# A change to a kernel

A Trainium2 kernel in Tile. Each change is traced through the code before it is run; then its result is given, and at the end why.

## The kernel

This version passes the check below.

~~~python
import heapq
import math
from contextlib import ExitStack
import numpy as np
import concourse.bass as bass
import concourse.tile as tile
from concourse import mybir
from concourse._compat import with_exitstack
from concourse.masks import make_identity
F32 = mybir.dt.float32
I32 = mybir.dt.int32
I16 = mybir.dt.int16
AF = mybir.ActivationFunctionType
ALU = mybir.AluOpType
AX = mybir.AxisListType
PSUM = bass.MemoryType.PSUM
DRAM = bass.MemoryType.DRAM
P = 128
HOP = 512
H, DH = 8, 64
NF = 256
LUT = 4096
NC4 = HOP // P
EPS = 1e-5
SHARE = dict(rows=5.0, copy=2.5, norm=11.0, turn=0.7, rotary=4.2, scores=6.4, exps=1.5, head=3.5,
             pair=0.8, gate=3.5, silu=0.8, group=7.0, affine=5.0)
TIMES = dict(rows=3, copy=5, norm=2, turn=4, rotary=4, scores=4, exps=1, head=8, pair=4, gate=1,
             silu=1, group=1, affine=1)
WHOLE = sum(SHARE[k] * TIMES[k] for k in SHARE)
RING = 8
UNITS = 32
SLOT = 24
HALF = SLOT // 2
STARTS = (0, 2, 4, *range(6, 35))
AFF = -999.8
SLACK, PATIENT, QUICK = 800.0, 18000, (2, 32)
FROM, TO, LEAD, NARROW = -900.0, -899.0, 8.0, 2
NT = 3
TWO_PI32 = float(np.float32(2.0 * np.pi))
ANG = TWO_PI32 / LUT
PI32 = TWO_PI32 / 2.0
TO_IDX = float(np.float32(LUT / (2.0 * np.pi)))
RSQRT_SEED = 0x5F3759DF
DMA_NS = 500.0
class Plan:
    WAIT = 300.0
    LAND = 2500.0
    OWN = 0.8
    def __init__(self):
        self.ops = []
        self.other = {}
        self.wait = []
        self.slack = self.WAIT
    def add(self, key, eng, dur, fn, r=(), w=(), other=None):
        if other:
            self.other[len(self.ops)] = other
        self.wait.append(self.slack)
        self.ops.append((key, eng, dur, fn, tuple(r), tuple(w)))
    def named(self, name):
        return {x for o in self.ops for x in (*o[4], *o[5]) if x[0] == name}
    def lend(self, t, e, at, free, ready, coming):
        if ready["ACT"] or free["ACT"] > t or (coming["ACT"] and coming["ACT"][0][0] <= t):
            return None
        while coming["DVE"] and coming["DVE"][0][0] <= t:
            _, i = heapq.heappop(coming["DVE"])
            heapq.heappush(ready["DVE"], (self.ops[i][0], i))
        held = sorted(ready["DVE"])[int(free["DVE"] <= t):]
        for o in sorted((o for o in held if o[1] in self.other),
                        key=lambda o: (self.other[o[1]][0] > self.ops[o[1]][2], o)):
            if True:
                start = max(free["ACT"], at[o[1]])
                if coming["ACT"] and coming["ACT"][0][0] < start + self.OWN * self.other[o[1]][0]:
                    continue
                ready["DVE"].remove(o)
                heapq.heapify(ready["DVE"])
                return o[1], start
        return None
    def emit(self):
        ops = self.ops
        after = [[] for _ in ops]
        count = [0] * len(ops)
        writer, readers = {}, {}
        for i, (_, _, _, _, r, w) in enumerate(ops):
            before = set()
            for x in r:
                if x in writer:
                    before.add(writer[x])
            for x in w:
                if x in writer:
                    before.add(writer[x])
                before.update(readers.get(x, ()))
            before.discard(i)
            for b in before:
                after[b].append(i)
            count[i] = len(before)
            for x in r:
                readers.setdefault(x, []).append(i)
            for x in w:
                writer[x] = i
                readers[x] = []
        at = [0.0] * len(ops)
        free, ready, coming = {}, {}, {}
        for _, eng, _, _, _, _ in ops:
            free.setdefault(eng, 0.0)
            ready.setdefault(eng, [])
            coming.setdefault(eng, [])
        for i, n in enumerate(count):
            if n == 0:
                heapq.heappush(coming[ops[i][1]], (0.0, i))
        left = len(ops)
        while left:
            best = None
            for e in free:
                if ready[e]:
                    t = free[e]
                elif coming[e]:
                    t = max(free[e], coming[e][0][0])
                else:
                    continue
                if best is None or t < best[0]:
                    best = (t, e)
            t, e = best
            lent = self.lend(t, e, at, free, ready, coming)
            if lent:
                i, t = lent
                e = "ACT"
                dur, fn = self.other[i]
            else:
                while coming[e] and coming[e][0][0] <= t:
                    _, i = heapq.heappop(coming[e])
                    heapq.heappush(ready[e], (ops[i][0], i))
                _, i = heapq.heappop(ready[e])
                _, _, dur, fn, _, _ = ops[i]
            fn()
            free[e] = t + dur
            end = t + dur + (self.LAND if e == "SP" else 0.0)
            left -= 1
            for j in after[i]:
                same = ops[j][1] == e and e != "SP"
                at[j] = max(at[j], end + (0.0 if same else self.wait[i]))
                count[j] -= 1
                if count[j] == 0:
                    heapq.heappush(coming[ops[j][1]], (at[j], j))
        return max(free.values())
@with_exitstack
def tile_audio_tower(ctx: ExitStack, tc: tile.TileContext, t: dict, out: bass.AP):
    nc = tc.nc
    n_seq, S = t["frames"].shape[0], t["frames"].shape[3]
    STEP = (S - 1) // NT
    N = S - STEP * (NT - 1)
    assert STEP + 1 == N <= P
    ROW0 = [i * STEP for i in range(NT)]
    N_X, N_IX, N_TRIG, N_HOT, N_PA = 2, 5, 5, 4, 4
    const = ctx.enter_context(tc.tile_pool(name="const", bufs=1))
    psum = ctx.enter_context(tc.tile_pool(name="psum", bufs=1, space=PSUM))
    dram = ctx.enter_context(tc.tile_pool(name="dram", bufs=1, space=DRAM))
    ident = const.tile([P, P], F32, name="ident")
    make_identity(nc, ident)
    xT_d = dram.tile([P, NC4, n_seq * S], F32, name="xT_d")
    sums_d = dram.tile([NF // UNITS, 2, n_seq, UNITS, S], F32, name="sums_d")
    f_d = dram.tile([NF // UNITS, P, 2, NC4, UNITS], F32, name="f_d")
    wv_d = dram.tile([NC4, P, HOP], F32, name="wv_d")
    h_d = dram.tile([n_seq, S, HOP], F32, name="h_d")
    class Buffers:
        def __init__(self, name, pool, psum, n_rows=2):
            self.name = name
            self.n_ring = 0
            self.n_rows = n_rows
            self.rows_of = [(name, "h", g) for g in range(H // 2)]
            self.probs = [(name, "prob", a) for a in range(H)]
            def sb(key, *shape):
                return pool.tile([P, *shape], F32, name=f"{name}_{key}")
            self.ring = [sb(f"ring{i}", HOP) for i in range(n_rows)]
            self.u = sb("u", NC4, S)
            self.dec = [
                self.u[:, 2 * i : 2 * i + 2, :].rearrange("p c s -> p (c s)")[
                    :, : STEP * (NT - 1) + S] for i in range(2)]
            self.qk = [self.u[:, 2 * i : 2 * i + 2, :] for i in range(2)]
            self.h = sb("h", NT, HOP)
            flat = self.h.rearrange("p i d -> p (i d)")
            self.v = flat.rearrange("p (g j d) -> p j g d", g=NC4, j=NT)
            self.yT = flat.rearrange("p (g s) -> p g s", g=NC4)[:, :, :S]
            self.xnT = sb("xnT", NC4, S)
            self.prob = sb("prob", H, NT, S)
            wide = self.prob.rearrange("p a b s -> p (a b s)")
            self.wide = wide
            self.table, self.turn = (
                wide[:, a * NT * S : a * NT * S + 4 * S].rearrange("p (i s) -> p i s", s=S)
                for a in (H - 4, H - 2))
            self.raw = wide[:, H * NT * S - 2 * S :].rearrange("p (i s) -> p i s", s=S)
            self.room = self.probs[:3]
            self.hres = wide[:, : NT * HOP].rearrange("p (i d) -> p i d", d=HOP)
            self.sqT = wide[:, : NC4 * S].rearrange("p (c s) -> p c s", s=S)
            k = NC4 * S
            self.rT = wide[:H, k : k + S]
            self.of_head = wide[:, k + S : k + S + NC4 * H].rearrange("p (c h) -> p c h", h=H)
            k += S + NC4 * H
            self.head_w = wide[:H, k : k + NC4 * P].rearrange("p (c d) -> p c d", d=P)
            self.mx = [sb(f"mx{i}", 2) for i in range(2)]
            for key in ("sm", "gv", "gr", "gu"):
                setattr(self, key, sb(key, NT, H))
            self.st = sb("st", NT, nc.vector.BN_STATS_DIM)
            self.mv = sb("mv", NT, 2)
            for key in ("lv", "lr", "lu"):
                setattr(self, key, sb(key, NT))
            self.W = psum.tile([P, 4, 512], F32, name=f"{name}_W")
            self.sets = [self]
        def k(self, key, *i):
            return (self.name, key, *i)
        def banks(self, *i):
            return [self.k("W", x) for x in i]
        def every(self, key, n):
            return [self.k(key, x) for x in range(n)]
        def load(self, plan, key, src, r=()):
            i = self.n_ring % self.n_rows
            self.n_ring += 1
            plan.add(key, "SP", DMA_NS, lambda: nc.sync.dma_start(self.ring[i], src), r,
                     (self.k("ring", i),))
            return i
    def copy(plan, key, eng, n, dst, src, r, w):
        if eng == "ACT":
            plan.add(key, eng, 220 + 0.833 * n, lambda: nc.scalar.copy(dst, src), r, w)
        else:
            plan.add(key, eng, 160 + 1.042 * n, lambda: nc.vector.tensor_copy(dst, src), r, w,
                     (220 + 0.833 * n, lambda: nc.scalar.copy(dst, src)))
    def rsqrt(plan, key, val, r, u, kv, kr, ku, early):
        def seed():
            nc.vector.tensor_scalar(
                u.bitcast(I32), val.bitcast(I32), 1, None, ALU.logical_shift_right
            )
            nc.vector.tensor_scalar(
                r.bitcast(I32), u.bitcast(I32), -1.0, float(RSQRT_SEED), ALU.mult, ALU.add
            )
        def newton():
            for _ in range(3):
                nc.vector.scalar_tensor_tensor(u, r, -0.5, r, ALU.mult, ALU.mult)
                nc.vector.tensor_tensor(u, u, val, ALU.mult)
                nc.vector.scalar_tensor_tensor(r, u, 1.5, r, ALU.add, ALU.mult)
        def patient():
            for _ in range(3):
                nc.gpsimd.tensor_tensor(u, r, r, ALU.mult)
                nc.gpsimd.tensor_tensor(u, u, val, ALU.mult)
                nc.gpsimd.tensor_scalar(u, u, -0.5, 1.5, ALU.mult, ALU.add)
                nc.gpsimd.tensor_tensor(r, r, u, ALU.mult)
        plan.add(key, "DVE", 400, seed, (kv,), (kr, ku))
        if early:
            plan.add(key, "DVE", 1600, newton, (kv,), (kr, ku))
        else:
            plan.add(key, "POOL", PATIENT, patient, (kv,), (kr, ku))
    def layernorm(plan, key, x, early):
        for i in range(NT):
            def stats(i=i):
                nc.vector.bn_stats(x.st[:N, i, :], x.h[:N, i, :])
                nc.vector.bn_aggr(x.mv[:N, i, :], x.st[:N, i, :])
            plan.add(key, "DVE", 850, stats, x.rows_of, (x.k("mv", i),))
        plan.add(
            key, "DVE", 200,
            lambda: nc.vector.tensor_scalar(x.lv[:N], x.mv[:N, :, 1], 1.0, EPS, ALU.mult, ALU.add),
            x.every("mv", NT), (x.k("lv"),),
        )
        rsqrt(plan, key, x.lv[:N], x.lr[:N], x.lu[:N], x.k("lv"), x.k("lr"), x.k("lu"),
              early)
        for i in range(NT):
            plan.add(
                key, "DVE", 490,
                lambda i=i: nc.vector.tensor_scalar(
                    x.h[:N, i, :], x.h[:N, i, :], x.mv[:N, i, 0:1], x.lr[:N, i : i + 1],
                    ALU.subtract, ALU.mult,
                ),
                (x.k("mv", i), x.k("lr")), x.rows_of,
            )
    def transposed(plan, key, x):
        for c in range(NC4):
            def go(c=c):
                for i in range(NT):
                    nc.tensor.transpose(
                        x.W[:, c, ROW0[i] : ROW0[i] + N], x.h[:N, i, c * P : (c + 1) * P],
                        ident[:N, :N],
                    )
            plan.add(key, "PE", 400, go, x.rows_of, x.banks(c))
    def rows(plan, key, x, lhsT, src, r, order=range(NT), src_r=(), banks=(0, 1, 2)):
        for c in range(NC4):
            k = x.load(plan, key, src[c], src_r)
            for to, i in zip(banks, order):
                plan.add(
                    key, "PE", 970,
                    lambda c=c, i=i, k=k, to=to: nc.tensor.matmul(
                        x.W[:N, to, :], lhsT[:, c, ROW0[i] : ROW0[i] + N], x.ring[k],
                        start=(c == 0), stop=(c == NC4 - 1)
                    ),
                    (*r, x.k("ring", k)), x.banks(to),
                )
    def columns(plan, key, x, bank, src, y=None):
        y = y or x
        k = x.load(plan, key, src)
        w = x.ring[k].rearrange("p (c n) -> p c n", n=P)
        for c in range(NC4):
            plan.add(
                key, "PE", 600,
                lambda c=c: nc.tensor.matmul(y.W[:, bank, :S], w[:, c, :], x.xnT[:, c, :],
                                             start=(c == 0), stop=(c == NC4 - 1)),
                (x.k("xnT"), x.k("ring", k)), y.banks(bank),
            )
    def attention(plan, keys, sq, x, eng, swap_m=None, early=False, quick=False):
        done = [0.0]
        plan.slack = plan.WAIT if early else SLACK
        def step(stage=None):
            if stage:
                done[0] += SHARE[stage]
            return keys(done[0] / WHOLE)
        def residual(key, load):
            for i in range(NT):
                f0 = 1 if i and not load else 0
                d, s = h_d[sq, ROW0[i] + f0 : ROW0[i] + N, :], x.h[f0:N, i, :]
                if load:
                    plan.add(key, "SP", DMA_NS, lambda d=d, s=s: nc.sync.dma_start(s, d),
                             (("h_d", sq),), x.rows_of)
                else:
                    plan.add(key, "SP", DMA_NS, lambda d=d, s=s: nc.sync.dma_start(d, s),
                             x.rows_of, (("h_d", sq),))
        hs, probs, room, us = x.rows_of, x.probs, x.room, x.every("u", 2)
        W3 = x.W[:N, :NT, :]
        plan.add(step(), "SP", DMA_NS, lambda: nc.sync.dma_start(x.u, t["frames"][sq]), (), us)
        rows(plan, step("rows"), x, x.u, t["dct"], us)
        copy(plan, step("copy"), eng, NT * HOP, x.h[:N], W3, x.banks(0, 1, 2), hs)
        residual(step(), False)
        layernorm(plan, step("norm"), x, early or quick)
        transposed(plan, step("turn"), x)
        copy(plan, step("copy"), eng, NC4 * S, x.xnT, x.W[:, :, :S], x.banks(0, 1, 2, 3), (x.k("xnT"),))
        rows(plan, step("rows"), x, x.xnT, wv_d, (x.k("xnT"),), range(NT - 1, -1, -1),
             ("wv_d",))
        copy(plan, step("copy"), eng, NT * HOP, x.v[:N], W3.rearrange("n j (g d) -> n j g d", d=P),
             x.banks(0, 1, 2), hs)
        plan.add(step(), "POOL", 4000, lambda: nc.gpsimd.memset(x.v[0:1, : NT - 1], 0.0), (), hs)
        plan.add(step(), "SP", DMA_NS, lambda: nc.sync.dma_start(x.table, t["turn_qk"]),
                 (), probs[-4:-2])
        def rotary(g):
            key = step("rotary")
            y = x.sets[g % len(x.sets)]
            qk, kq = x.qk[g % 2], x.k("u", g % 2)
            columns(plan, key, x, 0, t["wq"][g], y)
            columns(plan, key, x, 1, t["wk"][g], y)
            if swap_m is None:
                columns(plan, key, x, 2, t["wq_s"][g], y)
                columns(plan, key, x, 3, t["wk_s"][g], y)
            else:
                copy(plan, key, eng, 2 * S, x.raw, y.W[:, 0:2, :S], y.banks(0, 1), probs[-1:])
                for i in range(2):
                    plan.add(key, "PE", 600,
                             lambda i=i: nc.tensor.matmul(y.W[:, 2 + i, :S], swap_m, x.raw[:, i, :],
                                                          start=True, stop=True),
                             probs[-1:], y.banks(2 + i))
            plan.add(key, "DVE", 1500,
                     lambda: nc.vector.tensor_tensor(x.turn, y.W[:, :, :S], x.table, ALU.mult),
                     (*probs[-4:-2], *y.banks(0, 1, 2, 3)), probs[-2:])
            plan.add(key, "DVE", 870,
                     lambda: nc.vector.tensor_tensor(
                         qk, x.turn[:, 0:2], x.turn[:, 2:4], ALU.add),
                     probs[-2:], (kq,))
        def scores(g):
            key = step("scores")
            qk, kq = x.qk[g % 2], x.k("u", g % 2)
            for i in range(NT):
                z = (g * NT + i) % (2 * len(x.sets))
                b, y = z % 2 * 2, x.sets[z // 2]
                m, km = x.mx[(g * NT + i) % 2], x.k("mx", (g * NT + i) % 2)
                def go(i=i, b=b, y=y):
                    for a in range(2):
                        nc.tensor.matmul(
                            y.W[:N, b + a, :S], qk[a * DH : a * DH + DH, 0, ROW0[i] : ROW0[i] + N],
                            qk[a * DH : a * DH + DH, 1, :], start=True, stop=True)
                plan.add(key, "PE", 690, go, (kq,), y.banks(b, b + 1))
                plan.add(key, "DVE", 800,
                         lambda b=b, m=m, y=y: nc.vector.tensor_reduce(
                             m[:N], y.W[:N, b : b + 2, :S], AX.X, ALU.max),
                         y.banks(b, b + 1), (km,))
                plan.add(key, "DVE", 810,
                         lambda i=i, b=b, m=m, y=y: nc.vector.tensor_tensor(
                             x.prob[:N, 2 * g : 2 * g + 2, i, :], y.W[:N, b : b + 2, :S],
                             m[:N].unsqueeze(2).to_broadcast((N, 2, S)), ALU.subtract),
                         (km, *y.banks(b, b + 1)), probs[2 * g : 2 * g + 2])
        for half in range(2):
            for g in (2 * half, 2 * half + 1):
                rotary(g)
            for g in (2 * half, 2 * half + 1):
                scores(g)
        key = step("exps")
        for a0 in (0, H // 2):
            def exps(a0=a0):
                if eng == "DVE":
                    nc.scalar.activation(x.prob[:N, a0 : a0 + H // 2], x.prob[:N, a0 : a0 + H // 2],
                                         AF.Exp)
                for a in range(a0, a0 + H // 2):
                    for i in range(NT if eng == "ACT" else 0):
                        nc.scalar.activation(x.prob[:N, a, i, :], x.prob[:N, a, i, :], AF.Exp,
                                             accum_out=x.sm[:N, i, a : a + 1])
                if a0:
                    nc.scalar.activation(x.lu[:1, 0:1], x.lu[:1, 0:1], AF.Silu)
            plan.add(-1e9 if a0 else key, "ACT", 1400 + (7700 if eng == "ACT" else 3350), exps,
                     probs[a0 : a0 + H // 2] if early else probs if not a0 else (),
                     [*probs[a0 : a0 + H // 2], x.k("sm", a0), x.k("lu")])
        if eng == "DVE":
            for a in range(0, H, 2):
                plan.add(step(), "DVE", 2080,
                         lambda a=a: nc.vector.tensor_reduce(
                             x.sm[:N, :, a : a + 2].rearrange("p i h -> p h i"),
                             x.prob[:N, a : a + 2], AX.X, ALU.add),
                         probs[a : a + 2], (x.k("sm", a // 4 * 4),))
        for hd in range(H):
            key = step("head")
            a, d = hd, hd % 2
            y, y3 = x.sets[-1 - hd % len(x.sets)], x.sets[hd // 2 % len(x.sets)]
            plan.add(key, "SP", DMA_NS,
                     lambda hd=hd, d=d: nc.sync.dma_start(x.dec[d], t["decay"][hd]),
                     (), (us[d],))
            for jj in range(NT):
                j = NT - 1 - jj
                def go(a=a, jj=jj, j=j, y=y):
                    for i in range(NT):
                        nc.tensor.transpose(
                            y.W[:N, jj, ROW0[i] : ROW0[i] + N],
                            x.prob[:N, a, i, ROW0[j] : ROW0[j] + N], ident[:N, :N],
                        )
                plan.add(key, "PE", 400, go, (probs[a],), y.banks(jj))
            def decayed(a=a, d=d, y=y):
                window = x.dec[d][:N].rearrange("p (a s) -> p a s", a=1)
                w3 = bass.AP(
                    tensor=window.tensor, offset=window.offset,
                    ap=[list(window.ap[0]), [STEP, NT], [1, S]],
                )
                nc.vector.tensor_tensor(x.prob[:N, a], y.W[:N, :NT, :S], w3, ALU.mult)
            plan.add(key, "DVE", 1150, decayed, (us[d], *y.banks(0, 1, 2)),
                     (probs[a],))
            if hd % 2 == 0:
                continue
            for jj in range(NT):
                def go(g=hd // 2, jj=jj, y3=y3):
                    for b in range(2):
                        nc.tensor.matmul(
                            y3.W[b * DH : (b + 1) * DH, 3, :S],
                            x.v[:N, jj, g, b * DH : (b + 1) * DH],
                            x.prob[:N, 2 * g + b, jj, :], start=(jj == 0), stop=(jj == NT - 1))
                plan.add(key, "PE", 650, go, (*probs[hd - 1 : hd + 1], hs[hd // 2]), y3.banks(3))
            plan.add(step("pair"), "DVE", 550,
                     lambda g=hd // 2, y3=y3: nc.vector.tensor_copy(x.yT[:, g, :], y3.W[:, 3, :S]),
                     y3.banks(3), (hs[hd // 2],),
                     (450, lambda g=hd // 2, y3=y3: nc.scalar.copy(x.yT[:, g, :], y3.W[:, 3, :S])))
        key = step("gate")
        y = x.sets[-1]
        for g in range(NC4):
            columns(plan, key, x, g, t["wg"][g], y)
        plan.add(step("silu"), "ACT", 1270,
                 lambda y=y: nc.scalar.activation(x.u, y.W[:, :, :S], AF.Silu),
                 y.banks(0, 1, 2, 3), us)
        key = step("group")
        def tables():
            nc.sync.dma_start(x.of_head, t["of_head"])
            nc.sync.dma_start(x.head_w, t["head_w"])
        plan.add(key, "SP", 2 * DMA_NS, tables, (), (room[2],))
        if eng == "ACT":
            plan.add(key, "ACT", 1300,
                     lambda: nc.scalar.activation(x.sqT, x.yT, AF.Square), hs, room[:2])
        else:
            plan.add(key, "DVE", 1460,
                     lambda: nc.vector.tensor_tensor(x.sqT, x.yT, x.yT, ALU.mult), hs, room[:2],
                     (1240, lambda: nc.scalar.activation(x.sqT, x.yT, AF.Square)))
        for i in range(NT):
            def sums(i=i):
                for c in range(NC4):
                    nc.tensor.matmul(x.W[:N, 0, i * H : (i + 1) * H],
                                     x.sqT[:, c, ROW0[i] : ROW0[i] + N], x.of_head[:, c, :],
                                     start=(c == 0), stop=(c == NC4 - 1))
            plan.add(key, "PE", 820, sums, room, x.banks(0))
        def variance():
            f = lambda tl: tl[:N].rearrange("p i h -> p (i h)")
            nc.vector.scalar_tensor_tensor(f(x.gv), f(x.sm), EPS, f(x.sm), ALU.mult, ALU.mult)
            nc.vector.scalar_tensor_tensor(
                f(x.gv), x.W[:N, 0, : NT * H], 1.0 / DH, f(x.gv), ALU.mult, ALU.add)
        plan.add(key, "DVE", 480, variance, (x.k("sm", 0), x.k("sm", 4), *x.banks(0)), (x.k("gv"),))
        rsqrt(plan, key, x.gv[:N], x.gr[:N], x.gu[:N], x.k("gv"), x.k("gr"), x.k("gu"),
              early or quick)
        def factors():
            for i in range(NT):
                nc.tensor.transpose(x.W[:H, 1, ROW0[i] : ROW0[i] + N], x.gr[:N, i, :], ident[:N, :N])
        plan.add(step("turn"), "PE", 400, factors, (x.k("gr"),), x.banks(1))
        plan.add(step(), "DVE", 500,
                 lambda: nc.vector.tensor_copy(x.rT, x.W[:H, 1, :S]), x.banks(1), (room[1],))
        key = step("turn")
        for c in range(NC4):
            plan.add(key, "PE", 610,
                     lambda c=c: nc.tensor.matmul(x.W[:, c, :S], x.head_w[:, c, :], x.rT,
                                                  start=True, stop=True),
                     room[1:], x.banks(c))
        key = step("affine")
        plan.add(key, "DVE", 1460,
                 lambda: nc.vector.tensor_tensor(x.sqT, x.yT, x.W[:, :, :S], ALU.mult),
                 (*hs, *x.banks(0, 1, 2, 3)), room[:2])
        residual(step(), True)
        for c in range(NC4):
            plan.add(key, "DVE", 530,
                     lambda c=c: nc.vector.scalar_tensor_tensor(
                         x.u[:, c, :], x.sqT[:, c, :], gnb[:, c : c + 1], x.u[:, c, :],
                         ALU.add, ALU.mult),
                     room[:2], us)
        rows(plan, step("rows"), x, x.u, t["wo"], us)
        plan.add(step("copy"), "DVE", 1760,
                 lambda: nc.vector.tensor_tensor(x.h[:N], x.h[:N], W3, ALU.add),
                 x.banks(0, 1, 2), hs)
        residual(step(), False)
        layernorm(plan, step("norm"), x, early or quick)
        transposed(plan, step("turn"), x)
        key = step("copy")
        copy(plan, key, eng, NC4 * S, x.u, x.W[:, :, :S], x.banks(0, 1, 2, 3), us)
        plan.add(key, "SP", DMA_NS,
                 lambda: nc.sync.dma_start(xT_d[:, :, sq * S : (sq + 1) * S], x.u),
                 us, (("xT_d", sq),))
    def output(plan, key, sq, x, second=False):
        plan.slack = SLACK
        room, hs, sums, us = x.room, x.rows_of, x.u, x.every("u", 2)
        hres, h, order = x.hres, x.h, (0, 1, 2)
        if second:
            wide = x.wide[:, 3 * NT * S : 3 * NT * S + 2 * NT * HOP]
            hres, h = (wide[:, i * NT * HOP : (i + 1) * NT * HOP].rearrange("p (i d) -> p i d", d=HOP)
                       for i in range(2))
            sums, us, room, hs, order = x.xnT, [x.k("xnT")], x.probs[3:5], x.probs[4:7], (3, 0, 1)
        plan.add(key, "SP", 1, lambda: None, (), us)
        for b in range(NF // UNITS):
            m, r0 = b * UNITS // P, b * UNITS % P
            plan.add(key, "SP", DMA_NS,
                     lambda m=m, r0=r0, b=b: nc.sync.dma_start(
                         sums[r0 : r0 + UNITS, 2 * m : 2 * m + 2, :],
                         sums_d[b, :, sq].rearrange("k n s -> n k s")),
                     (("sums_d", sq, b), *us), (x.k("sums", sq, b),))
        for i in range(NT):
            plan.add(
                key, "SP", DMA_NS,
                lambda i=i: nc.sync.dma_start(
                    hres[:N, i, :], h_d[sq, ROW0[i] : ROW0[i] + N, :]),
                (("h_d", sq),), room,
            )
        rows(plan, key, x, sums, t["proj"],
             (*us, *(x.k("sums", sq, b) for b in range(NF // UNITS))), banks=order)
        for j, n in ((0, 3),) if not second else ((0, 1), (1, 2)):
            plan.add(key, "ACT", 220 + 427 * n,
                     lambda j=j, n=n: nc.scalar.activation(
                         h[:N, j : j + n], x.W[:N, order[j] : order[j] + n, :], AF.Silu),
                     x.banks(*order[j : j + n]), hs)
        plan.add(key, "DVE", 1760,
                 lambda: nc.vector.tensor_tensor(h[:N], h[:N], hres[:N], ALU.add),
                 room, hs)
        for i in range(NT):
            f0 = 1 if i else 0
            plan.add(
                key, "SP", DMA_NS,
                lambda i=i, f0=f0: nc.sync.dma_start(
                    out[sq, ROW0[i] + f0 : ROW0[i] + N, :], h[f0:N, i, :]),
                hs, (("out", sq, i),),
            )
    pools = {}
    now = {}
    used = {}
    def new(name, i, shape, dt=F32, bufs=1, pool="work"):
        now[name, i] = pools[pool].tile(shape, dt, tag=name, name=name, bufs=bufs)
        return now[name, i]
    def place(name, bufs):
        used[name] = used.get(name, -1) + 1
        return used[name] % bufs
    def every(i):
        return [("ix", i, z) for z in range(SLOT)]
    def ffn_round(plan, k0, blk, ring):
        plan.slack = plan.WAIT
        r, sq0 = len(ring), ring[0]
        n_banks = -(-r // 4)
        inside = [min(4, r - 4 * bk) for bk in range(n_banks)]
        spread = {1: 4, 2: 2, 3: 1, 4: 1}
        full = SLOT if r > 1 else 4 * N_HOT
        slots, room = [[]], full
        for c in range(NC4):
            for n in range(UNITS):
                b0 = 0
                while b0 < r:
                    if not room:
                        slots.append([])
                        room = full
                    nb = min(room, r - b0)
                    slots[-1].append((n, c, b0, nb, full - room))
                    b0 += nb
                    room -= nb
        banks, hot, xs, fs = {}, {}, {}, {}
        key = k0
        for parts in slots:
            first, last = parts is slots[0], parts is slots[-1]
            L = sum(o[3] for o in parts)
            E = L * S
            for c in dict.fromkeys(o[1] for o in parts):
                if c not in xs:
                    y, fz = xs[c], fs[c] = place("xT", N_X), place("f", N_X)
                    plan.add(key - 10, "SP", DMA_NS,
                             lambda c=c, fz=fz: nc.sync.dma_start(
                                 new("f", fz, [P, 2, UNITS], bufs=N_X), f_d[blk, :, :, c, :]),
                             ("f_d",), (("f", fz),))
                    plan.add(key - 10, "SP", DMA_NS,
                             lambda c=c, y=y: nc.sync.dma_start(
                                 new("xT", y, [P, RING * S], bufs=N_X)[:, : r * S],
                                 xT_d[:, c, sq0 * S : (sq0 + r) * S]),
                             [("xT_d", sq) for sq in ring], (("xT", y),))
            for n, c in dict.fromkeys((o[0] // 4 * 4, o[1]) for o in parts):
                if (n, c) not in hot:
                    z = hot[n, c] = place("hot", N_HOT)
                    plan.add(key - 4, "SP", DMA_NS,
                             lambda n=n, c=c, z=z: nc.sync.dma_start(
                                 new("hot", z, [P, 4, 2, 32], bufs=N_HOT),
                                 t["hot"][:, c, blk * UNITS + n : blk * UNITS + n + 4]),
                             (), (("hot", z),))
            x = [place("ix", N_IX) for _ in range(2)]
            for n, c, b0, nb, at in parts:
                def index(x=x, n=n, b0=b0, nb=nb, at=at, y=xs[c], fz=fs[c]):
                    f = now["f", fz]
                    nc.vector.tensor_scalar(
                        ix[:, x[0], at * S : (at + nb) * S],
                        now["xT", y][:, b0 * S : (b0 + nb) * S],
                        f[:, 0, n : n + 1], f[:, 1, n : n + 1], ALU.mult, ALU.add)
                def index_act(x=x, n=n, b0=b0, nb=nb, at=at, y=xs[c], fz=fs[c]):
                    f = now["f", fz]
                    nc.scalar.activation(
                        ix[:, x[0], at * S : (at + nb) * S],
                        now["xT", y][:, b0 * S : (b0 + nb) * S], AF.Identity,
                        bias=f[:, 1, n : n + 1], scale=f[:, 0, n : n + 1])
                plan.add(key, "DVE", 276 + 0.521 * nb * S, index,
                         (("f", fs[c]), ("xT", xs[c])), (("ix", x[0], at),),
                         (376 + 0.834 * nb * S, index_act))
            def quarter(x=x, E=E):
                nc.vector.tensor_scalar(
                    ix[:, x[1], :E], ix[:, x[0], :E], float(LUT // 4), None, ALU.add)
            plan.add(key, "DVE", 170 + 0.26 * E, quarter, every(x[0]), every(x[1]))
            def mask(x=x, E=E):
                for i in ([slice(x[0], x[1] + 1)] if x[0] < x[1] else [slice(i, i + 1) for i in x]):
                    nc.vector.tensor_scalar(ix[:, i, :E], ix[:, i, :E], LUT - 1, LUT // 2,
                                            ALU.bitwise_and, ALU.bitwise_xor)
            plan.add(key, "DVE", 170 + 0.26 * 2 * E, mask, (), [*every(x[0]), *every(x[1])])
            for k in (1, 0):
                w = sorted(place("trig", N_TRIG) for _ in range(2))
                run = L // len(w)
                assert run * len(w) == L
                def sines(k=k, x=x, w=w, run=run, L=L):
                    if len(w) > 1:
                        o = trig[:, w[0] : w[1] + 1 : w[1] - w[0], : run * S]
                        i = ix[:, x[1 - k], : L * S].rearrange("p (h e) -> p h e", h=2)
                    else:
                        o, i = trig[:, w[0], : L * S], ix[:, x[1 - k], : L * S]
                    nc.scalar.activation(o, i, AF.Sin, bias=-PI32, scale=ANG)
                plan.add(key, "ACT", 115 + 0.8333 * E, sines, every(x[1 - k]),
                         [("trig", h) for h in w])
                if first:
                    banks[k] = [place("pa", N_PA) for _ in range(n_banks)]
                for h, z in enumerate(w):
                    mine = [(n, c, b, at + b - b0 - h * run) for n, c, b0, nb, at in parts
                            for b in range(b0, b0 + nb) if 0 <= at + b - b0 - h * run < run]
                    def go(k=k, z=z, mine=mine, first=first and h == 0):
                        if first:
                            for p in banks[k]:
                                new("pa", p, [P, 512], bufs=N_PA, pool="bank")
                        step = 4 if 1 in inside else 2
                        for some in dict.fromkeys((n // step, c) for n, c, *_ in mine):
                            for bk, p in enumerate(banks[k]):
                                q = inside[bk]
                                wide = spread[q]
                                for n, c, b, at in mine:
                                    if (n // step, c) != some or b // 4 != bk:
                                        continue
                                    g = b - 4 * bk + q * (n % wide)
                                    nc.tensor.matmul(
                                        now["pa", p][g * 32 : g * 32 + 32, :S],
                                        now["hot", hot[n // 4 * 4, c]][:, n % 4, k, :],
                                        trig[:, z, at * S : (at + 1) * S],
                                        start=(n < wide and c == 0),
                                        stop=(n >= UNITS - wide and c == NC4 - 1),
                                    )
                    plan.add(key - 1, "PE", 156 * run, go,
                             (("trig", z), *(("hot", hot[o[0] // 4 * 4, o[1]]) for o in mine)),
                             [("pa", p) for p in banks[k]])
                key += L / SLOT
                if not last:
                    continue
                for bk, p in enumerate(banks[k]):
                    q, sq = inside[bk], sq0 + 4 * bk
                    plan.add(key, "DVE", 490,
                             lambda p=p, rows=32 * q * spread[q]: nc.vector.tensor_copy(
                                 new("part", 0, [P, S])[:rows], now["pa", p][:rows, :S]),
                             (("pa", p),), ("part",),
                             (450, lambda p=p, rows=32 * q * spread[q]: nc.scalar.copy(
                                 new("part", 0, [P, S])[:rows], now["pa", p][:rows, :S])))
                    def store(k=k, q=q, sq=sq):
                        part, wide = now["part", 0], spread[q]
                        if wide == 1:
                            nc.sync.dma_start(
                                sums_d[blk, k, sq : sq + q].rearrange("q n s -> (q n) s"),
                                part[: q * 32])
                            return
                        for g in range(4):
                            b, u = g % q, g // q
                            nc.sync.dma_start(sums_d[blk, k, sq + b, u::wide],
                                              part[g * 32 + u : g * 32 + 32 : wide, :])
                    plan.add(key, "SP", DMA_NS * (4 if spread[q] > 1 else 1), store, ("part",),
                             [("sums_d", sq + b, blk) for b in range(q)])
    def load(key, *shape):
        tl = const.tile([P, *shape], F32, name=key)
        nc.sync.dma_start(tl, t[key])
        return tl
    gnb = load("gnb", NC4)
    def affine(plan, key, x):
        both = x.wide[:, : 2 * NC4 * NF]
        whole = x.wide[:, 2 * NC4 * NF : 3 * NC4 * NF].bitcast(I32)
        fs, fb = both[:, : NC4 * NF], both[:, NC4 * NF :]
        wf = x.xnT.rearrange("p c s -> p (c s)")[:, : NC4 * NF]
        probs = x.probs[:4]
        def fetch():
            for tl, key in ((fs, "fw"), (fb, "fb")):
                nc.sync.dma_start(tl.rearrange("p (c n) -> p c n", n=NF), t[key])
        plan.add(key, "SP", 2 * DMA_NS, fetch, (), probs)
        plan.add(key, "ACT", 1100, lambda: nc.scalar.activation(fs, fs, AF.Abs), (), probs)
        def go():
            nc.vector.tensor_scalar(fs, fs, 1.0, None, ALU.add)
            nc.vector.reciprocal(fs, fs)
            nc.vector.tensor_scalar(fs, fs, TO_IDX, None, ALU.mult)
            nc.vector.tensor_scalar(fb, fb, TO_IDX, None, ALU.mult)
            nc.vector.tensor_copy(whole, fb)
            nc.vector.tensor_copy(wf, whole)
            nc.vector.tensor_tensor(fb, fb, wf, ALU.subtract)
            nc.vector.tensor_scalar(whole, whole, LUT - 1, None, ALU.bitwise_and)
            nc.vector.tensor_copy(wf, whole)
            nc.vector.tensor_tensor(fb, fb, wf, ALU.add)
        plan.add(key, "DVE", 14000, go, (), [x.k("xnT"), *probs])
        def store():
            b4 = both.rearrange("p (k c n) -> p k c n", k=2, n=NF)
            for blk in range(NF // UNITS):
                nc.sync.dma_start(f_d[blk], b4[:, :, :, blk * UNITS : (blk + 1) * UNITS])
        plan.add(key, "SP", NF // UNITS * DMA_NS, store, probs, ("f_d",))
    def centre(plan, key, x):
        wide = x.wide
        w = wide[:, : NC4 * HOP].rearrange("p (c d) -> p c d", d=HOP)
        w3 = wide[:, : NC4 * HOP].rearrange("p (n e) -> p n e", e=DH)
        m = wide[:, NC4 * HOP : NC4 * HOP + NC4 * H]
        probs = x.room
        def fetch():
            for c in range(NC4):
                nc.sync.dma_start(w[:, c, :], t["wv"][c])
        plan.add(key, "SP", NC4 * DMA_NS, fetch, (), probs)
        def go():
            nc.vector.tensor_reduce(m, w3, AX.X, ALU.add)
            nc.vector.tensor_scalar(m, m, 1.0 / DH, None, ALU.mult)
            nc.vector.tensor_tensor(
                w3, w3, m.unsqueeze(2).to_broadcast((P, NC4 * H, DH)), ALU.subtract)
        plan.add(key, "DVE", 5000, go, (), probs)
        def store():
            for c in range(NC4):
                nc.sync.dma_start(wv_d[c], w[:, c, :])
        plan.add(key, "SP", NC4 * DMA_NS, store, probs, ("wv_d",))
    plan = Plan()
    inner = ExitStack()
    A = Buffers("a", const, psum)
    first = inner.enter_context(tc.tile_pool(name="early", bufs=1))
    swap_m = first.tile([P, P], F32, name="swap_m")
    for i in range(2):
        nc.vector.tensor_copy(swap_m[:, i::2], ident[:, 1 - i :: 2])
    B = Buffers("b", first,
                inner.enter_context(tc.tile_pool(name="early_psum", bufs=1, space=PSUM)), 4)
    B.sets = [B, A]
    centre(plan, -999.93, B)
    affine(plan, AFF, A)
    attention(plan, lambda x: -1000.0 + x, 0, B, "ACT", swap_m, True)
    ix = trig = None
    def swap():
        nonlocal ix, trig
        inner.close()
        pools["work"] = ctx.enter_context(tc.tile_pool(name="work", bufs=1))
        pools["bank"] = ctx.enter_context(tc.tile_pool(name="bank", bufs=1, space=PSUM))
        ix = pools["work"].tile([P, N_IX, SLOT * S], I16, name="ix")
        trig = pools["work"].tile([P, N_TRIG, HALF * S], F32, name="trig")
    plan.add(-99.0, "SP", 1, swap, (), [
        *plan.named("b"), *((z, y) for z in ("xT", "f") for y in range(N_X)), "part",
        *(("hot", z) for z in range(N_HOT)), *(("trig", z) for z in range(N_TRIG)), *(z for i in range(N_IX) for z in every(i))])
    attention(plan, lambda x: FROM + (TO - FROM) * x, 1, A, "ACT", None, True)
    life = NF // UNITS
    n_rounds = STARTS[-1] + life
    rings, key_of = [], [0.0]
    for rd in range(n_rounds):
        rings.append([q for q, st in enumerate(STARTS) if st <= rd < st + life])
        key_of.append(key_of[-1] + 2.0 * UNITS * NC4 * len(rings[-1]) / SLOT)
    times, p, k = [], 2, max(TO, 0.0)
    while p < n_seq:
        due = [(key_of[STARTS[q]] - LEAD - k) / (q - p + 1) for q in range(p, n_seq)]
        for _ in range(int(np.argmin(due)) + 1):
            times.append(k)
            k += min(due)
            p += 1
    times.append(k)
    events = []
    for rd in range(n_rounds):
        events.append((key_of[rd], 3, lambda rd=rd: ffn_round(plan, key_of[rd], rd % life, rings[rd])))
    shift = [0.0] * len(times)
    for q, st in enumerate(STARTS):
        b = int(q > 0 and STARTS[q - 1] == st)
        k = key_of[st + life] + 3 + b
        after = [i for i, y in enumerate(times[:-1]) if y >= k]
        if after:
            k = times[after[0]] + shift[after[0]]
            shift[after[0]] += 7.5
        events.append((k, 0, lambda k=k, q=q, second=b == 1 and not after: output(
            plan, k, q, A, second)))
    for i in range(len(times) - 1):
        k, e = times[i] + shift[i], times[i + 1]
        narrow = len(rings[int(np.searchsorted(key_of, k, "right")) - 1]) <= NARROW
        events.append((k, 1, lambda k=k, e=e, i=i, narrow=narrow: attention(
            plan, lambda x: k + (e - k) * x, 2 + i, A, "ACT" if narrow else "DVE",
            quick=QUICK[0] <= i + 2 < QUICK[1])))
    for _, _, go in sorted(events, key=lambda y: y[:2]):
        go()
    with tc.manual_schedule():
        plan.emit()
def _constants(S):
    f = np.float32
    k = np.arange(HOP)[:, None].astype(np.float64)
    tt = np.arange(HOP)[None, :].astype(np.float64)
    d = np.cos(np.pi * (2.0 * tt + 1.0) * k / (2.0 * HOP))
    scale = np.full((HOP, 1), np.sqrt(2.0 / HOP))
    scale[0, 0] = np.sqrt(1.0 / HOP)
    dct = (scale * d).astype(f)
    c = {"dct": _rows(dct.T)}
    half = DH // 2
    sv = ((np.arange(0, DH, 2, dtype=f) + f(0.4 * DH)) / f(1.4 * DH)).astype(f)
    power = (np.arange(S, dtype=f) / f(512)).astype(f)
    zeta = np.power(sv[None, :].astype(np.float64), power[:, None]).astype(f)
    freq = (np.arange(half, dtype=f) / f(half)).astype(np.float64)
    inv_freq = (f(1.0) / np.power(10000.0, freq).astype(f)).astype(f)
    ang = (np.arange(S, dtype=f)[:, None] * inv_freq[None, :]).astype(np.float64)
    sin, cos = np.sin(ang).astype(f), np.cos(ang).astype(f)
    both = []
    for val in (cos, sin):
        for z in (zeta, (f(1.0) / zeta).astype(f)):
            both.append(np.tile(np.repeat(val * z, 2, axis=-1).T, (2, 1)))
    for b in both[2:]:
        b[0::2] *= f(-1.0)
    c["turn_qk"] = np.ascontiguousarray(np.stack(both, 1))
    lo, hi = f(math.log(1.0 / 32)), f(math.log(1.0 / 512))
    step = np.arange(H, dtype=f) / f(H - 1)
    lin = (lo * (f(1.0) - step) + hi * step).astype(f)
    lin[-1] = hi
    gam = (f(1.0) - np.exp(lin.astype(np.float64)).astype(f)).astype(f)
    off = (S - 1) // NT * (NT - 1)
    dist = np.abs(np.arange(P)[:, None] + off - np.arange(off + S)[None, :])
    dec = np.power(gam.astype(np.float64)[:, None, None], dist[None].astype(np.float64))
    c["decay"] = dec.astype(f)
    d = np.arange(HOP)
    c["of_head"] = np.zeros((P, NC4, H), f)
    c["of_head"][d % P, d // P, d // DH] = 1.0
    return c
def _features(w):
    return np.ascontiguousarray(w.reshape(-1, P, w.shape[-1]).transpose(1, 0, 2))
def _rows(w):
    return np.ascontiguousarray(w.reshape(-1, P, w.shape[-1]))
def _columns(w):
    return np.ascontiguousarray(
        w.reshape(NC4, P, NC4, P).transpose(2, 1, 0, 3)
    ).reshape(NC4, P, HOP)
def _layout(x, W_Q, W_K, W_V, W_G, W_O, gn_weight, gn_bias, W, B_param, attn_cos, attn_sin, pc, psn):
    nb, length = x.shape
    pad = HOP - length % HOP
    S = (length + pad) // HOP
    fr = np.pad(x, ((0, 0), (0, pad))).reshape(nb, S, NC4, P)
    a = {"frames": np.ascontiguousarray(fr.transpose(0, 3, 2, 1))}
    def heads(w):
        return w.transpose(1, 0, 2).reshape(HOP, H * DH)
    a["wq"], a["wk"], a["wg"] = _columns(heads(W_Q)), _columns(heads(W_K)), _columns(W_G)
    a["wq_s"], a["wk_s"] = (
        _columns(heads(w).reshape(HOP, -1, 2)[:, :, ::-1].reshape(HOP, -1)) for w in (W_Q, W_K))
    a["wv"], a["wo"] = _rows(heads(W_V)), _rows(W_O)
    a["head_w"] = np.zeros((H, NC4, P), np.float32)
    d = np.arange(HOP)
    a["head_w"][d // DH, d // P, d % P] = gn_weight
    a["gnb"] = np.ascontiguousarray(gn_bias.reshape(NC4, P).T)
    a["fw"], a["fb"] = _features(W.T), _features(B_param.T)
    n = np.arange(NF)
    att = np.stack([_features(attn_cos.T), _features(attn_sin.T)], 2)
    hot = np.zeros((P, NC4, NF, 2, 32), np.float32)
    hot[:, :, n, :, n % 32] = att.transpose(3, 0, 1, 2)
    a["hot"] = hot
    pr = np.stack([pc.T.reshape(-1, P, HOP), psn.T.reshape(-1, P, HOP)], 1)
    a["proj"] = np.ascontiguousarray(pr.reshape(-1, P, HOP))
    a.update(_constants(S))
    return a, S
_ARGS = [
    "x", "L0_attn_W_Q", "L0_attn_W_K", "L0_attn_W_V", "L0_attn_W_G", "L0_attn_W_O",
    "L0_attn_gn_weight", "L0_attn_gn_bias", "L0_ffn_W", "L0_ffn_B_param",
    "L0_ffn_attn_cos", "L0_ffn_attn_sin", "L0_ffn_proj_cos_w", "L0_ffn_proj_sin_w",
]
def kernel(**inputs):
    import concourse.bacc as bacc
    from concourse.bass_utils import run_bass_kernel_spmd
    arrays, S = _layout(*(np.asarray(inputs[k]) for k in _ARGS))
    nb = np.asarray(inputs["x"]).shape[0]
    nc = bacc.Bacc("TRN2", target_bir_lowering=False, num_devices=1,
                   dynamic_dma_scratch_size=1024)
    aps = {
        k: nc.dram_tensor(f"in_{k}", a.shape, mybir.dt.from_np(a.dtype), kind="ExternalInput").ap()
        for k, a in arrays.items()
    }
    out = nc.dram_tensor("out", (nb, S, HOP), F32, kind="ExternalOutput").ap()
    with tile.TileContext(nc) as tc:
        tile_audio_tower(tc, aps, out)
    r = run_bass_kernel_spmd(nc, [{f"in_{k}": a for k, a in arrays.items()}], core_ids=[0])
    return r.results[0]["out"]
~~~

## The check

Each version is built for the chip and then run in the instruction-level simulator with its race detector on. The run must end, and the outputs must be finite and agree with the reference within bounds. A version can fail by a data race, a semaphore race, a deadlock, NaN or inf, wrong values, a read of memory that it has not written, or a refusal by the build. The simulator fills memory that was never written with NaN and refuses most reads of bytes that still belong to an earlier tile. Tile gives a tile its slot at its first write; tiles of one tag take their slots in the order in which the code first writes them, while other ready work may be reordered; a deadlock over slots is found when the kernel is built.

## Change 1, to the kernel above

~~~diff
--- before.py
+++ after.py
@@ -556,6 +556,71 @@
                     out[sq, ROW0[i] + f0 : ROW0[i] + N, :], h[f0:N, i, :]),
                 hs, (("out", sq, i),),
             )
+    def closing(plan, key, sq, x):
+        plan.slack = SLACK
+        last = (n_rounds - 1) % life
+        whose, r1 = last * UNITS // P, last * UNITS % P
+        n0, n1 = 3 * NT * S, 3 * NT * S + (NT + 2) * HOP
+        wide = x.wide[:, n0:n1].rearrange("p (i d) -> p i d", d=HOP)
+        hres, ends, order = wide[:, :NT], wide[:, NT:], (3, 0, 1)
+        sums = x.wide[:, n1 : n1 + NC4 * S].rearrange("p (c s) -> p c s", s=S)
+        def fetch():
+            for g in range(P // UNITS):
+                for k in range(2):
+                    nc.sync.dma_start(ends[g * UNITS : (g + 1) * UNITS, k, :],
+                                      t["proj"][2 * whose + k][r1 : r1 + UNITS])
+        ours = x.k("closing")
+        plan.add(key, "SP", 1, lambda: None, (), (*x.probs[3:], ours))
+        plan.add(key, "POOL", 2000, lambda: nc.gpsimd.memset(
+            sums[r1 : r1 + UNITS, 2 * whose : 2 * whose + 2, :], 0.0), (ours,), (x.k("sums", sq, last),))
+        plan.add(key, "SP", 2 * P // UNITS * DMA_NS, fetch, (ours,), (x.k("ends"),))
+        for b in range(NF // UNITS):
+            if b == last:
+                continue
+            m, r0 = b * UNITS // P, b * UNITS % P
+            plan.add(key, "SP", DMA_NS,
+                     lambda m=m, r0=r0, b=b: nc.sync.dma_start(
+                         sums[r0 : r0 + UNITS, 2 * m : 2 * m + 2, :],
+                         sums_d[b, :, sq].rearrange("k n s -> n k s")),
+                     (("sums_d", sq, b), ours), (x.k("sums", sq, b),))
+        for i in range(NT):
+            plan.add(
+                key, "SP", DMA_NS,
+                lambda i=i: nc.sync.dma_start(
+                    hres[:N, i, :], h_d[sq, ROW0[i] : ROW0[i] + N, :]),
+                (("h_d", sq), ours), (x.k("res", i),))
+        for c in (2, 3, 0, 1):
+            j = x.load(plan, key, t["proj"][c])
+            some = range(c // 2 * 4, c // 2 * 4 + 4)
+            for i in range(NT):
+                plan.add(
+                    key, "PE", 1050,
+                    lambda c=c, i=i, j=j: nc.tensor.matmul(
+                        x.W[:N, order[i], :], sums[:, c, ROW0[i] : ROW0[i] + N], x.ring[j],
+                        start=(c == 2), stop=False),
+                    (ours, *(x.k("sums", sq, b) for b in some), x.k("ring", j)), x.banks(order[i]))
+        for k in (1, 0):
+            for i in range(NT):
+                plan.add(
+                    key, "PE", 1050,
+                    lambda k=k, i=i: nc.tensor.matmul(
+                        x.W[:N, order[i], :], x.xnT[:, k, ROW0[i] : ROW0[i] + N], ends[:, k, :],
+                        start=False, stop=(k == 0)),
+                    (x.k("ends"), ("last", k)), x.banks(order[i]))
+        for i in range(NT):
+            f0 = 1 if i else 0
+            plan.add(key, "ACT", 650,
+                     lambda i=i: nc.scalar.activation(x.h[:N, i], x.W[:N, order[i], :], AF.Silu),
+                     (*x.banks(order[i]), *(x.rows_of if i else ())),
+                     (x.k("end", i), *(() if i else x.rows_of)))
+            plan.add(key, "DVE", 650,
+                     lambda i=i: nc.vector.tensor_tensor(
+                         x.h[:N, i], x.h[:N, i], hres[:N, i], ALU.add),
+                     (x.k("res", i),), (x.k("end", i),))
+            plan.add(key, "SP", DMA_NS,
+                     lambda i=i, f0=f0: nc.sync.dma_start(
+                         out[sq, ROW0[i] + f0 : ROW0[i] + N, :], x.h[f0:N, i, :]),
+                     (x.k("end", i),), (("out", sq, i),))
     pools = {}
     now = {}
     used = {}
@@ -567,23 +632,25 @@
         return used[name] % bufs
     def every(i):
         return [("ix", i, z) for z in range(SLOT)]
-    def ffn_round(plan, k0, blk, ring):
+    def ffn_round(plan, k0, blk, ring, final):
         plan.slack = plan.WAIT
         r, sq0 = len(ring), ring[0]
         n_banks = -(-r // 4)
         inside = [min(4, r - 4 * bk) for bk in range(n_banks)]
         spread = {1: 4, 2: 2, 3: 1, 4: 1}
         full = SLOT if r > 1 else 4 * N_HOT
-        slots, room = [[]], full
+        sizes = [4, 4, 8, *[full] * 7] if final else [full]
+        slots, room = [[]], sizes[-1]
         for c in range(NC4):
             for n in range(UNITS):
                 b0 = 0
                 while b0 < r:
                     if not room:
                         slots.append([])
-                        room = full
+                        sizes = sizes[: max(1, len(sizes) - 1)]
+                        room = sizes[-1]
                     nb = min(room, r - b0)
-                    slots[-1].append((n, c, b0, nb, full - room))
+                    slots[-1].append((n, c, b0, nb, sizes[-1] - room))
                     b0 += nb
                     room -= nb
         banks, hot, xs, fs = {}, {}, {}, {}
@@ -684,6 +751,12 @@
                     continue
                 for bk, p in enumerate(banks[k]):
                     q, sq = inside[bk], sq0 + 4 * bk
+                    if final:
+                        plan.add(key, "DVE", 490,
+                                 lambda k=k, p=p: nc.vector.tensor_copy(A.xnT[:, k, :], now["pa", p][:, :S]),
+                                 (("pa", p), *(() if k else (A.k("xnT"),))),
+                                 (("last", k), *((A.k("xnT"),) if k else ())))
+                        continue
                     plan.add(key, "DVE", 490,
                              lambda p=p, rows=32 * q * spread[q]: nc.vector.tensor_copy(
                                  new("part", 0, [P, S])[:rows], now["pa", p][:rows, :S]),
@@ -797,9 +870,15 @@
     times.append(k)
     events = []
     for rd in range(n_rounds):
-        events.append((key_of[rd], 3, lambda rd=rd: ffn_round(plan, key_of[rd], rd % life, rings[rd])))
+        events.append((key_of[rd], 3, lambda rd=rd: ffn_round(
+        plan, key_of[rd], rd % life, rings[rd], rd == n_rounds - 1)))
     shift = [0.0] * len(times)
+    assert len(rings[-1]) == 1
     for q, st in enumerate(STARTS):
+        if q == n_seq - 1:
+            events.append((key_of[st + life - 1] + 4, 0, lambda k=key_of[st + life - 1] + 4: closing(
+                plan, k, n_seq - 1, A)))
+            continue
         b = int(q > 0 and STARTS[q - 1] == st)
         k = key_of[st + life] + 3 + b
         after = [i for i, y in enumerate(times[:-1]) if y >= k]
~~~

### Trace

1. The hunks in order.
- New `closing`: uses `A.wide` from element 3\*NT\*S on, `A.ring`, `A.W` banks 3, 0, 1, `A.xnT[:, 0:2]`, `A.h`, DRAM `proj`, `sums_d`, `h_d`, `out`. It adds plan keys `closing`, `ends`, `res`, `end`, `("last", k)`.
- `ffn_round` gains `final`; `sizes` replaces the constant `full`.
- The tail of the final round copies `pa` into `A.xnT[:, k, :]` instead of into `part` and `sums_d`.
- The event list passes `final` for the last round; sequence 31 gets `closing` in place of `output`.

2. Numbers. `STARTS` has 3 + 29 = 32 entries, the last 34, so `n_rounds` = 42. The ring at round 41 holds only starts above 33, so one sequence, 31, and the assertion holds. `last` = 41 % 8 = 1, `whose` = 0, `r1` = 32. The input length is not printed. S = 313 satisfies the assertion (STEP 104, N 105) and serves as an example.

3. Does the carved region fit? `n0` = 2817, which is exactly where `probs[3]` starts. `n1` = 2817 + 5\*512 = 5377. `sums` ends at 5377 + 1252 = 6629, below 8\*3\*313 = 7512. `hres`, `ends` and `sums` are disjoint. `output` for sequence 30 keeps `hres` in elements 0..1535 and sums in `u`, so nothing overlaps. `(*x.probs[3:], ours)` as written keys places the marker after every earlier user of those probs, and each new writer reads `ours`.

4. Slot sizes in the final round. r = 1, so `full` = 16 and `sizes` = [4, 4, 8, 16 x 7], sum 128 = NC4\*UNITS. First trip: room 16, `at` = 16 - 16 = 0 up to 15. Each new slot drops the last element; after six drops the seventh 16 is in use, then 8, 4, 4. The 8 covers c = 3, n 16..23; the 4s cover n 24..27 and 28..31. `run` is 8, 4, 2, so `run * len(w) == L` holds. Hot groups are aligned to 4, using at most four per slot. For a round that is not final, `sizes[: max(1, 0)]` stays `[full]`, so the old behaviour remains.

5. Accumulation flags in these slots. `wide` = 4: start is true at n = 0..3, c = 0, one for each 32-partition group; stop at n 28..31, c = 3, in both halves of the last slot. Distinct column groups are distinct quadrants, so one group's clear leaves the others alone. All 128 partitions of `pa` are written before `now["pa", p][:, :S]` is copied.

6. Is the copied bank usable without gathering rows? Group g holds units with n % 4 == g. `hot` is zero except in column n % 32, so other rows of that group hold exact zeros. `ends` repeats `proj[k][32:64]` in all four groups of 32 partitions. Contracting over 128 partitions yields each unit once. k is the same index as in `sums_d[blk, k]` and `proj` is stacked as 2\*m + k, so `2 * whose + k` is right.

7. Block 1 in the ordinary sum. The loop skips b = 1, and the memset zeroes `sums[32:64, 0:2, :]`, which is SBUF, legal for GpSimd, and starts at a quadrant. Blocks 0, 2, 3 fill the other rows of chunks 0 and 1; blocks 4..7 fill chunks 2 and 3. The matmul for c reads `range(c // 2 * 4, c // 2 * 4 + 4)`: 4..7 for c = 2, 3 and 0..3 for c = 0, 1. Key 1 is supplied by the memset. No element is unwritten.

8. Who writes `sums_d[b, :, 31]`? Rounds 34..40 have blocks 2..7 and 0; all are added before `closing`, whose event key is `key_of[41] + 4`. Block 1 is neither stored nor read. Round 41 is added at `key_of[41]`, before `closing`, so `("last", k)` has a writer when it is read.

9. Is `A.xnT` free at the final copies? The k = 1 copy comes first and writes `A.k("xnT")`, so it follows every attention's readers. The k = 0 copy reads that key, so it follows the k = 1 copy and writes other columns. The closing matmuls read `("last", k)`. No later plan entry touches `xnT`, because `b` is zero for every distinct start and the `second` form of output never occurs.

10. PSUM in `closing`. Each bank 3, 0, 1 gets start at c == 2, then 3, 0, 1, then k = 1 and k = 0 with stop; bank keys as writes keep that order. Output 30 at `key_of[41] + 3` is added earlier and holds banks 0..2 until its Silu has read them, by the same keys. The `pa` matmuls that run in between belong to another tile; the Trainium skill states that `first_mm` clears only the bank holding the output, so open sums in `A.W` survive. The total 4 + 2 matmuls per bank matches the reference sum.

11. `A.h` reuse. The i = 0 Silu writes `rows_of`, so it waits for output 30's stores, which read `hs`. Silu i = 1, 2 read `rows_of`, so they follow it. Each add waits for `("res", i)` and `("end", i)`; each store reads `("end", i)`. Rows from `f0` = 1 on keep the stores disjoint. `h_d` for 31 is keyed to attention's last residual store. A DMA load lands before use since the real waits are generated from tile accesses; the plan only has to emit writers first, which these keys do.

12. Could the smaller slots disturb the order of `hot` first writes? Suspicion: z = 1 might be requested before z = 0. Each load carries `(("hot", z),)` as a write, after the readers of the previous tile of z. Those readers run in unit order, h = 0 then h = 1, on keys that only grow. The last slots use two, one and one loads, continuing the rotation. Lending of an `index` to ACT can delay one slot's mask, yet DVE picks the lower key as soon as it is ready. No printed line reverses two loads, though the emission order comes from simulated times and was not replayed in full.

13. Names and arity. `closing` reads `n_rounds` and `life` only when called, after both are assigned. The loop lambdas bind `c`, `i`, `j`, `k` by default. `ffn_round` receives five arguments. `x.load` indexes `proj[c]` as `rows` did. No new tile is allocated.

14. Weighing. The riskiest new access is the matmul reading `x.xnT[:, k, ...]` across all 128 partitions against `ends`; it is closed by the `("last", k)` key, the zero columns of `hot` and the four-fold `fetch`. A residual risk lies in the emission order of rotating tags. No fault was found; the forecast is that the version passes.

Verdict before the run: it passes the check (chance of passing: 87 in 100).

### Result

The version passed the check. It also gave the right result on a Trainium2 chip.

## Why change 1 passed

A near version produced NaN or inf:

~~~text
NonfiniteError: sums_d_69 has 20032 nan elements, 100%
~~~

From that version to this one (the hunks that bear on the fault; one other is left out):

~~~diff
--- before.py
+++ after.py
@@ -559,20 +559,27 @@
     def closing(plan, key, sq, x):
         plan.slack = SLACK
-        us, last = x.every("u", 2), NF // UNITS - 1
-        rows_of = [P, P, P - UNITS, P - UNITS]
-        ends = x.wide[:, NT * HOP : (NT + 2) * HOP].rearrange("p (k d) -> p k d", d=HOP)
+        last = (n_rounds - 1) % life
+        whose, r1 = last * UNITS // P, last * UNITS % P
+        n0, n1 = 3 * NT * S, 3 * NT * S + (NT + 2) * HOP
+        wide = x.wide[:, n0:n1].rearrange("p (i d) -> p i d", d=HOP)
+        hres, ends, order = wide[:, :NT], wide[:, NT:], (3, 0, 1)
+        sums = x.wide[:, n1 : n1 + NC4 * S].rearrange("p (c s) -> p c s", s=S)
         def fetch():
             for g in range(P // UNITS):
                 for k in range(2):
                     nc.sync.dma_start(ends[g * UNITS : (g + 1) * UNITS, k, :],
-                                      t["proj"][2 + k][P - UNITS :])
+                                      t["proj"][2 * whose + k][r1 : r1 + UNITS])
         ours = x.k("closing")
-        plan.add(key, "SP", 1, lambda: None, (), (*us, *x.room, *x.rows_of, ours))
+        plan.add(key, "SP", 1, lambda: None, (), (*x.probs[3:], ours))
+        plan.add(key, "POOL", 2000, lambda: nc.gpsimd.memset(
+            sums[r1 : r1 + UNITS, 2 * whose : 2 * whose + 2, :], 0.0), (ours,), (x.k("sums", sq, last),))
         plan.add(key, "SP", 2 * P // UNITS * DMA_NS, fetch, (ours,), (x.k("ends"),))
-        for b in range(last):
+        for b in range(NF // UNITS):
+            if b == last:
+                continue
             m, r0 = b * UNITS // P, b * UNITS % P
             plan.add(key, "SP", DMA_NS,
                      lambda m=m, r0=r0, b=b: nc.sync.dma_start(
-                         x.u[r0 : r0 + UNITS, 2 * m : 2 * m + 2, :],
+                         sums[r0 : r0 + UNITS, 2 * m : 2 * m + 2, :],
                          sums_d[b, :, sq].rearrange("k n s -> n k s")),
                      (("sums_d", sq, b), ours), (x.k("sums", sq, b),))
@@ -581,16 +588,16 @@
                 key, "SP", DMA_NS,
                 lambda i=i: nc.sync.dma_start(
-                    x.hres[:N, i, :], h_d[sq, ROW0[i] : ROW0[i] + N, :]),
+                    hres[:N, i, :], h_d[sq, ROW0[i] : ROW0[i] + N, :]),
                 (("h_d", sq), ours), (x.k("res", i),))
-        for c in range(NC4):
+        for c in (2, 3, 0, 1):
             j = x.load(plan, key, t["proj"][c])
-            some = range(4) if c < 2 else range(4, last)
+            some = range(c // 2 * 4, c // 2 * 4 + 4)
             for i in range(NT):
                 plan.add(
                     key, "PE", 1050,
                     lambda c=c, i=i, j=j: nc.tensor.matmul(
-                        x.W[:N, i, :], x.u[: rows_of[c], c, ROW0[i] : ROW0[i] + N],
-                        x.ring[j][: rows_of[c]], start=(c == 0), stop=False),
-                    (ours, *(x.k("sums", sq, b) for b in some), x.k("ring", j)), x.banks(i))
+                        x.W[:N, order[i], :], sums[:, c, ROW0[i] : ROW0[i] + N], x.ring[j],
+                        start=(c == 2), stop=False),
+                    (ours, *(x.k("sums", sq, b) for b in some), x.k("ring", j)), x.banks(order[i]))
         for k in (1, 0):
             for i in range(NT):
~~~

The riskiest assumption is which block the final round computes. That round stores nothing in `sums_d`, since `if final:` copies `pa` to `A.xnT` and continues. Block numbers rotate with `rd % life`. `n_rounds` is 42, so the final block is 41 % 8 = 1. Sequence 31, started at round 34, gets blocks 2 to 7 and 0 stored by round 40.

The near version had `last = NF // UNITS - 1`, which is 7, and looped `for b in range(last)`. It therefore loaded `sums_d[1, :, 31]`, which nobody writes. The message fits by count: `20032` = 2 · 32 · 313, one block and sequence with S = 313, all of it NaN. That version also left out the stored block 7, and it took the `proj` rows for `ends` from `t["proj"][2 + k][P - UNITS :]`, rows of another block.

Here `last = (n_rounds - 1) % life` and `if b == last: continue` skip exactly the unstored block. The memset gives its rows in `sums` zeros, so full 128-row matmuls read only written data. `t["proj"][2 * whose + k][r1 : r1 + UNITS]` pairs the on-chip result with block 1's weights. The rule comes from the code, plus the checker's NaN fill of unwritten memory.

The trace in hindsight. The forecast was right. Steps 2, 7 and 8 decided it: the final block is 1, its rows are zeroed, and its DRAM copy is neither stored nor read. Step 6 closed the matching weight rows. The example S = 313 in step 2 is confirmed by 20032 / 64 = 313, so the bounds 2817, 5377, 6629 and 7512 in step 3 hold. Step 12 rested partly on an emission order not replayed in full; the passing result settles that doubt for this build. Step 14 named the `xnT` matmul as riskiest, whereas the near version broke on the block choice.

To carry over. When a change keeps the last round's result on chip instead of storing it, compute that round's rotating block number from the round count. Check that every remaining DRAM read has a stored block, and that the weight rows belong to the kept one.
